# A change to a kernel

A Trainium2 kernel in raw Bass. Each change is traced through the code before it is run; then its result is given, and at the end why.

## The inputs

From the reference program:

~~~python
kernel_name = 'mk_gnn_preln_d4_gnn_r8_3b8757'
~~~

The reference program's inputs, by name, type and shape:

~~~text
x: float32 [12500, 32]
src: int32 [400000]
dst: int32 [400000]
edge_attr_3: float32 [400000, 3]
edge_attr_32: float32 [400000, 32]
edge_attr_5: float32 [400000, 5]
edge_weight1: float32 [400000, 1]
L1_gnn_Wq: float32 [32, 32]
L1_gnn_Wk: float32 [32, 32]
L1_gnn_Wv: float32 [32, 32]
L1_gnn_Wo: float32 [32, 32]
L2_gnn_W: float32 [32, 32]
L3_gnn_W: float32 [6, 8, 8]
~~~

## The kernel

This version passes the check below. Parts that the changes do not touch are left out, as marked.

~~~python
from contextlib import ExitStack
import math
import numpy as np
import concourse.bass as bass
from concourse import mybir
F32 = mybir.dt.float32
I32 = mybir.dt.int32
I16 = mybir.dt.int16
BF16 = mybir.dt.bfloat16
F32R = mybir.dt.float32r
ALU = mybir.AluOpType
ACT = mybir.ActivationFunctionType
AX_X = mybir.AxisListType.X
P = 128
D = 32
G = 4
J = 25
CH = D * J
RING = 5
# ... lines 20 to 22 left out
BIG = 1.0e30
# ... lines 24 to 30 left out
START = 1
HALF = CH // 2
M_COL, Z_COL = D, D + D // 2
LAYER3_TERMS = [(0, 0), (0, 1)] + [(c, i) for c in (1, 2, 3) for i in (2, 3, 4)] + [(c, 5) for c in range(4, 9)]
def gnn_kernel(nc, x_in, src_c, src_pe, dst_c, dst_w, pattern_c, sh_c, wq, wk, wv, wo, w2, w3,
               c_ones, c_tri, c_group, c_iota, c_half, c_sel, c_expand, c_coupling, c_target, out):
    KT = x_in.shape[1]
    NCH = src_c.shape[0]
    TURNS = NCH // RING
    PIECES = KT // PT
    N_PAD = KT * P
    GE = NCH * CH
    E = G * GE
    PC = PT * D
    H1 = KT // H0
    KEYS = PE_MAX * (NCH + 2)
    assert NCH % RING == 0 and KT % PT == 0 and all(sum(PE_COLS[l]) % b[l] == 0 for l in range(LAYERS) for b in (TILE_BUFS, BIT_BUFS))
    assert all(len(set(PE_COLS[l])) == 1 and PE_COLS[l][0] % TILE_BUFS[l] == 0 for l in range(LAYERS))
    h_table = nc.dram_tensor("h_table", [N_PAD, D], F32, kind="Internal").ap()
# ... lines 50 to 55 stand in the diff
    sums_chunks = sums.rearrange("(c p j) f -> c p (j f)", p=P, j=J)
    attn_chunks = attn.rearrange("(c p j) f -> c p (j f)", p=P, j=J)
    with ExitStack() as ctx:
        def sb(name, shape, dt=F32):
            return ctx.enter_context(nc.sbuf_tensor(name, shape, dt))
        def sem(name):
            return ctx.enter_context(nc.semaphore(name))
        def sems(name, n=RING):
            return [sem(f"{name}{r}") for r in range(n)]
        xs = sb("xs", [P, KT, D])
        end_row = sb("end_row", [P, KT], I32)
        begin_row = sb("begin_row", [P, KT], I32)
        part_mask = sb("part_mask", [P, 4, KT])
        part_mean = sb("part_mean", [P, 4, KT])
        counts = sb("counts", [P, KT])
        border = sb("border", [P, 3, 2 * D])
        ln = sb("ln", [P, 4, PT])
        aw = sb("aw", [P, 6, PT])
        idx = sb("idx", [P, RING, J], I32)
        first_idx = sb("first_idx", [G, 1], I32)
        first_q = sb("first_q", [G, D])
# ... lines 77 to 82 stand in the diff
        keys = sb("keys", [P, RING, PE_MAX * P], I16)
        h0_of = sb("h0_of", [P, KEYS], I16)
        h0_mask = sb("h0_mask", [P, PE_MAX, H0])
        tile_rows = sb("tile_rows", [P, H0 * D])
        target = sb("target", [P, H1, 2], I16)
        one_hots = [sb(f"one_hot{b}", [P, H1, P], F32R) for b in range(max(TILE_BUFS))]
        bit_hots = [sb(f"bit_hot{b}", [P, H1, P], BF16)[:, :, :] for b in range(2)]
        work = sb("work", [P, 14, CH])
        (hT, qT, keep, qh, prod, u, d, Z, ph, O, mz_m, mz, nb, s_sb) = (work[:, k, :] for k in range(14))
        one_hot_lo = work[:, 5:7, :].rearrange("p a c -> p (a c)").bitcast(BF16).rearrange("p (j n) -> p j n", n=P)
        one_hot_hi = work[:, 7:9, :].rearrange("p a c -> p (a c)").bitcast(BF16)[:, 0:J * KT]\
            .rearrange("p (j n) -> p j n", n=KT)
# ... lines 95 to 101 stand in the diff
        weighted = [qT, qh, prod]
        bit_hots.append(nb[:, 0:H1 * P // 2].bitcast(BF16).rearrange("p (h n) -> p h n", n=P))
        spare = work[:, 13, 6 * PC - 3 * CH:CH]
        dst_t = spare[:, 0:RING * J].bitcast(I32).rearrange("p (r j) -> p r j", j=J)
        dst_parts = spare[:, RING * J:RING * J + 2 * J].bitcast(I32).rearrange("p (a j) -> p a j", j=J)
        dst_pairs = spare[:, RING * J + 2 * J:RING * J + 4 * J].bitcast(I16).rearrange("p (a j b) -> p a j b", j=J, b=2)
        part_bias = hT[:, 0:4 * KT].rearrange("p (a k) -> p a k", k=KT)
        ones, tri = mx[:, 0:P], mx[:, P:2 * P]
        group_ones = sb("group_ones", [P, P])
        iota = sb("iota", [P, P], I16)
        half = sb("half", [P, 3])
        sel = sb("sel", [P, SH, P], BF16)
# ... lines 114 to 122 left out
        eps = sb("eps", [P, 1])
# ... lines 124 to 131 left out
        early = work[:, 2:10, :].rearrange("p a c -> p (a c)")[:, 0:6 * KEYS].rearrange("p (a k) -> p a k", a=3)
        src_i, src_f = [early[:, k, :].bitcast(I32) for k in (0, 1)], [early[:, k, :] for k in (2, 1)]
        key_i16 = stage(P, -(-KEYS // 2)).bitcast(I16)[:, 0:KEYS]
        bd_q = sb("bd_q", [P, P])
        bd_vo = sb("bd_vo", [P, P])
        bd_w2 = sb("bd_w2", [P, P])
        bd_t = sb("bd_t", [P, SH, P])
        banks = [ctx.enter_context(nc.psum_tensor(f"bank{b}", [P, 512], F32)) for b in range(6)]
        bcast = banks[0:3]
        tile_banks = banks[3:6] + banks[0:2]
        node_ps = banks[5]
        acc = ctx.enter_context(nc.psum_tensor("acc", [P, 2, 512], F32))
        consts_loaded, weights_loaded, x_loaded = sem("consts_loaded"), sem("weights_loaded"), sem("x_loaded")
        zeros_ready, q_zeroed = sem("zeros_ready"), sem("q_zeroed")
        idx_loaded, dwin_loaded, edge_loaded = sems("idx_loaded"), sems("dwin_loaded"), sems("edge_loaded")
        dst_loaded = sems("dst_loaded")
        rows_gathered = [sems(f"rows_gathered{a}_") for a in range(2)]
# ... lines 149 to 157 stand in the diff
        shT_ready = sem("shT_ready")
        bcast_ready, weighted_ready, weighted_used = sems("bcast_ready", 3), sems("weighted_ready", 3), sems("weighted_used", 3)
        msg_copied = sem("msg_copied")
        mask_made = sem("mask_made")
        step = sem("step")
        h_ready, h_stored = sem("h_ready"), sems("h_stored", 2)
        q_ready, q_stored, q_scattered = sem("q_ready"), sem("q_stored"), sem("q_scattered")
        first_loaded, first_gathered, first_stored = sem("first_loaded"), sem("first_gathered"), sem("first_stored")
        node_index_ready, node_gathered = sem("node_index_ready"), sems("node_gathered", PIECES)
        border_loaded = sem("border_loaded")
        prep_lhs, prep_ps = sem("prep_lhs"), sem("prep_ps")
        var_ready, std_ready = sem("var_ready"), sem("std_ready")
        part_in, part_exp = sem("part_in"), sem("part_exp")
        mix_in, mix_ps, mix_out = sem("mix_in"), sem("mix_ps"), sem("mix_out")
        x_ready, x_stored = sem("x_ready"), sem("x_stored")
        block = ctx.enter_context(nc.Block())
        def use(l, t, more=0):
            return t + (l * TURNS + 1 + more)
# ... lines 176 to 193 left out
        def chunk_no(l, t, r, more=0):
            return t * RING + (l * NCH + r + 1 + more)
        @block.sync
        def _(sp):
# ... lines 198 to 208 left out
            sp.wait_ge(zeros_ready, 1)
            for g in range(G):
# ... lines 211 to 218 left out
                store_h(q)
            sp.wait_ge(keys_ready, 1)
            sp.dma_start(key_rows.rearrange("c k -> (c k)").rearrange("(p n) -> p n", p=P), key_i16).then_inc(keys_stored, 16)
            def load_keys(l, t, chunk):
                n = PE_COLS[l][chunk % RING] * P
                c = bass.ds(chunk if t is None else t * RING + chunk, 1)
                sp.dma_start(keys[:, chunk % RING, 0:n], key_rows[c, PE_MAX * P - n:PE_MAX * P].broadcast_to([P, n]))\
                    .then_inc(keys_loaded[chunk % RING], 16)
            for l in range(LAYERS):
                if l == 0:
# ... lines 229 to 234 stand in the diff
                    for r in range(RING):
# ... lines 236 to 245 stand in the diff
                            sp.dma_start(dst_t[:, r, :], dst_c[c].rearrange("o p j -> (o p) j")).then_inc(dst_loaded[r], 16)
                        if l == 1:
                            sp.wait_ge(first_stored, 16)
                            sp.wait_ge(edge_used[r], t + START)
                            sp.dma_start(edge_in[:, r, :], q_chunks[c].rearrange("o p c -> (o p) c")).then_inc(edge_loaded[r], 16)
                        if l == 3:
                            sp.wait_ge(edge_used[r], t + (TURNS + START))
                            sp.dma_start(edge_in[:, r, 0:J * SH], sh_c[c].rearrange("o p c -> (o p) c")).then_inc(edge_loaded[r], 16)
                        sp.wait_ge(one_hot_made, tile_no(one_hot_base, l, t, first_tile(l, max(r - 2, 0)) + START))
                        load_keys(l, t, r + 2)
                if l == 3:
                    sp.wait_ge(edge_used[0], 2 * TURNS + START)
                    sp.dma_start(edge_in[:, 0, 0:J * SH], sh_c[NCH]).then_inc(edge_loaded[0], 16)
                for r in range(RING):
                    sp.wait_ge(outs_stored[r], 16 * (l + 1) * TURNS + START)
                if l == 1:
                    last = attn_chunks[NCH - 1:NCH, D - 1:3 * D:D, (J - 1) * 2 * D:J * 2 * D]
                    sp.dma_start(border[:, :, :], last.broadcast_to([P, 3, 2 * D])).then_inc(border_loaded, 16)
                else:
                    last = sums_chunks[NCH - 1:NCH, D - 1:3 * D:D, (J - 1) * D:J * D]
                    sp.dma_start(border[:, :, 0:D], last.broadcast_to([P, 3, D])).then_inc(border_loaded, 16)
# ... lines 267 to 278 left out
        def _(pool):
            for l in range(LAYERS):
                if l == 1:
                    pool.wait_ge(q_zeroed, 16 * TURNS)
                    for q in range(PIECES):
                        pool.wait_ge(q_ready, q + 1)
                        for k in range(q * PT, (q + 1) * PT):
                            nc.gpsimd.indirect_dma_start(
                                out=q_edges[:, :], out_offset=bass.IndirectOffsetOnAxis(ap=begin_row[:, k:k + 1], axis=0),
# ... lines 288 to 290 left out
                    nc.gpsimd.indirect_dma_start(
                        out=first_q[:, :], out_offset=None, in_=q_table[:, :],
                        in_offset=bass.IndirectOffsetOnAxis(ap=first_idx[:, :], axis=0)).then_inc(first_gathered, 16)
# ... lines 294 to 298 left out
                with pool.Fori(0, TURNS) as t:
                    for r in range(RING):
                        pool.wait_ge(rows_used[r], use(l, t, START - 1))
                        pool.wait_ge(idx_loaded[r], use(l, t) * 16)
                        pool.sem_inc(chunk_begun, 1)
                        for j in range(J - PE_COLS[l][r]):
                            nc.gpsimd.indirect_dma_start(
                                out=rows[:, r, j * D:(j + 1) * D], out_offset=None, in_=h_table[:, :],
                                in_offset=bass.IndirectOffsetOnAxis(ap=idx[:, r, j:j + 1], axis=0)).then_inc(rows_gathered[l % 2][r], 16)
                if l == 0:
                    pool.wait_ge(node_index_ready, 1)
                for r in range(RING):
                    pool.wait_ge(outs_stored[r], 16 * (l + 1) * TURNS + START)
                table, width = (attn, 2 * D) if l == 1 else (sums, D)
                for k in range(KT):
                    nc.gpsimd.indirect_dma_start(
                        out=node_rows[:, k * width:(k + 1) * width], out_offset=None, in_=table[:, :],
# ... lines 316 to 322 stand in the diff
                nc.scalar.activation(ln[:, 2, :], ln[:, 1, :], ACT.Sqrt, bias=eps[:, :], scale=1.0 / D).then_inc(std_ready, 1)
            def mix_copy(n, scale):
                act.wait_ge(mix_ps, n + 1)
                nc.scalar.activation(nT[:, 1, :], node_ps[:, 0:PC], ACT.Copy, scale=scale).then_inc(mix_out, 1)
            def store(l, t, r, chunks, width):
                act.wait_ge(outs_ready[r], use(l, t))
                act.dma_start(chunks[bass.ds(t * RING + r, 1)].rearrange("o p c -> (o p) c"),
                              outs[:, r, 0:width]).then_inc(outs_stored[r], 16)
            def cast_one_hot(l, t, i):
                act.wait_ge(one_hot_made, tile_no(one_hot_base, l, t, i + 1 + START))
                nc.scalar.activation(one_hots[i % TILE_BUFS[l]][:, :, :], bit_hots[i % BIT_BUFS[l]], ACT.Copy).then_inc(one_hot_cast, 1)
            def cast_first(l):
                for i in range(PE_COLS[l][0] + TILE_BUFS[l]):
                    cast_one_hot(l, None, i)
            def cast_next(l, t, r, which):
                for i in tiles(l, r + 1, which):
                    cast_one_hot(l, t, i + TILE_BUFS[l])
            for q in range(PIECES):
                std(q)
            act.wait_ge(zeros_ready, 1)
            cast_first(0)
            with act.Fori(0, TURNS) as t:
# ... lines 345 to 350 stand in the diff
                std(PIECES + q)
                mix_copy(q, float(D) ** -0.5)
            cast_first(1)
# ... lines 354 to 361 stand in the diff
                    act.wait_ge(rise_ready, n)
                    nc.scalar.activation(d, rise, ACT.Relu, scale=-1.0).then_inc(p_in, 1)
                    nc.scalar.activation(u, rise, ACT.Relu).then_inc(decay_in, 1)
                    act.wait_ge(p_in, n)
                    nc.scalar.activation(d, d, ACT.Exp, scale=-1.0).then_inc(p_ready, 1)
                    act.wait_ge(decay_in, n)
                    nc.scalar.activation(u, u, ACT.Exp, scale=-1.0).then_inc(decay_ready, 1)
                    nc.scalar.activation(mz_m, mx[:, 1:CH + 1], ACT.Copy, scale=half[:, 0:1]).then_inc(mz_m_ready, 1)
                    cast_next(1, t, r, range(2, PE_MAX))
                    store(1, t, r, attn_chunks, 2 * CH)
# ... lines 372 to 377 left out
            with act.Fori(0, TURNS) as t:
                for r in range(RING):
                    cast_next(2, t, r, range(PE_MAX))
                    store(2, t, r, sums_chunks, CH)
# ... lines 382 to 385 left out
            with act.Fori(0, TURNS) as t:
                for r in range(RING):
                    cast_next(3, t, r, range(PE_MAX))
                    act.wait_ge(weighted_used[2], t * (6 * RING) + (6 * r + 6 + START))
                    nc.scalar.activation(s_sb.rearrange("p (a c) -> p a c", a=2), acc[:, :, 0:HALF], ACT.Copy).then_inc(msg_copied, 1)
                    store(3, t, r, sums_chunks, CH)
        @block.tensor
        def _(pe):
            for s in weighted_used:
                pe.sem_inc(s, START)
# ... lines 396 to 421 left out
            with pe.Fori(0, NCH) as c:
                gather_next(0, c, range(2))
                pe.wait_ge(one_hot_ready, c + (1 + START))
                pe.wait_ge(counts_added, c + START)
# ... lines 426 to 430 left out
            pe.wait_ge(counts_added, NCH + START)
# ... lines 432 to 439 left out
            with pe.Fori(0, NCH) as c:
                gather_next(1, c, range(PE_COLS[1][0]))
                pe.wait_ge(prod_ready, c + 1)
                pe.wait_ge(score_copied, c + START)
# ... lines 444 to 450 left out
            with pe.Fori(0, NCH) as c:
# ... lines 452 to 454 left out
            def spread(c, n):
                pe.wait_ge(weighted_ready[n % 3], c * 6 + (n // 3 + START))
# ... lines 457 to 461 left out
            def couple(c, n):
                pe.wait_ge(weighted_ready[n % 3], c * 6 + (n // 3 + 1 + START))
                if n == 0:
                    pe.wait_ge(msg_copied, c + START)
# ... lines 466 to 468 left out
            with pe.Fori(0, NCH) as c:
                gather_next(3, c, range(1))
                for n in range(3):
                    spread(c, n)
                gather_next(3, c, range(1, TILE_BUFS[3]))
                for n in range(2 * SH):
                    couple(c, n)
                    if n == SH - 2:
                        gather_next(3, c, range(TILE_BUFS[3], PE_COLS[3][0]))
                    if n + 3 < 2 * SH:
# ... lines 479 to 485 stand in the diff
                steps[0] += 1
                ins.then_inc(step, 1)
                v.wait_ge(step, steps[0])
            def by_edge(ap):
                return ap.rearrange("p (i j) -> p j i", j=J)
            def pairs(ap):
                return ap.rearrange("p a (n b) -> p a n b", b=2)
# ... lines 493 to 500 stand in the diff
            nc.vector.memset(bd_t[:, :, :], 0.0)
            link(nc.vector.memset(counts[:, :], 0.0))
            def layer_norm(n, q):
                x = xs[:, q * PT:(q + 1) * PT, :]
                xc = nt[:, 0, :].rearrange("p (k f) -> p k f", f=D)
                sq = nt[:, 1, :].rearrange("p (k f) -> p k f", f=D)
                link(nc.vector.reduce_sum(ln[:, 0, :], x, axis=AX_X))
                link(nc.vector.tensor_scalar(ln[:, 0, :], ln[:, 0, :], -1.0 / D, None, ALU.mult))
                link(nc.vector.tensor_tensor(xc, x, spread_over(ln[:, 0, :], D), ALU.add))
                link(nc.vector.tensor_tensor(sq, xc, xc, ALU.mult))
# ... lines 511 to 516 left out
                nc.vector.scalar_tensor_tensor(out=h.rearrange("p (k f) -> p k f", f=D), in0=xc, scalar=0.0,
                                               in1=spread_over(ln[:, 3, :], D), op0=ALU.max, op1=ALU.mult).then_inc(h_ready, 1)
# ... lines 519 to 529 left out
            link(nc.vector.tensor_scalar(src_f[1], src_f[0], 1.0 / H0, 0.5 / H0 - 0.5, ALU.mult, ALU.add))
            link(nc.vector.tensor_scalar(src_f[1], src_f[1], 2.0 ** 23 + 2.0 ** 22, None, ALU.add))
            link(nc.vector.tensor_scalar(src_f[1], src_f[1], -(2.0 ** 23 + 2.0 ** 22), None, ALU.add))
            link(nc.vector.scalar_tensor_tensor(out=src_f[0][:, KEYS:2 * KEYS], in0=src_f[1][:, KEYS:2 * KEYS], scalar=-float(H0),
                                                in1=src_f[0][:, KEYS:2 * KEYS], op0=ALU.mult, op1=ALU.add))
# ... lines 535 to 537 left out
            nc.vector.scalar_tensor_tensor(out=key_i16, in0=src_f[1][:, 0:KEYS], scalar=float(P), in1=src_f[0][:, 0:KEYS],
                                           op0=ALU.mult, op1=ALU.add).then_inc(keys_ready, 1)
            def make_one_hot(l, t, i):
# ... lines 541 to 545 left out
                nc.vector.tensor_tensor(pairs(bit_hots[i % BIT_BUFS[l]]),
                                        pairs(keys[:, chunk % RING, q * P:(q + 1) * P].unsqueeze(1)).broadcast_to(by_pair),
                                        target[:, :, :].unsqueeze(2).broadcast_to(by_pair), ALU.is_equal).then_inc(one_hot_made, 1)
            def mask_h0(l, t, chunk):
                n = PE_COLS[l][chunk % RING]
                at = chunk * PE_MAX + PE_MAX - n
                of = h0_of[:, bass.ds(at if t is None else t * (RING * PE_MAX) + at, n)]
                nc.vector.tensor_tensor(h0_mask[:, 0:n, :], of.unsqueeze(2).broadcast_to([P, n, H0]),
                                        iota[:, 0:H0].unsqueeze(1).broadcast_to([P, n, H0]), ALU.is_equal).then_inc(mask_made, 1)
            def pick(l, t, i):
                (chunk, q), b = place(l, i), i % TILE_BUFS[l]
                if q == 0:
                    mask_h0(l, t, chunk)
                    v.wait_ge(mask_made, (t * RING if t is not None else 0) + (l * (NCH + 1) + chunk + 1))
# ... lines 560 to 562 left out
                nc.vector.tensor_tensor(tile_rows[:, :].rearrange("p (h f) -> p h f", f=D),
                                        tile_banks[b][:, 0:H0 * D].rearrange("p (h f) -> p h f", f=D),
                                        spread_over(h0_mask[:, q, :], D), ALU.mult).then_inc(tile_used, 1)
# ... lines 566 to 581 left out
            v.wait_ge(weights_loaded, (5 + G) * 16)
# ... lines 583 to 589 left out
            for n, m in ((0, 0), (1, 2)):
                last = nc.vector.tensor_copy(w_t_wide[:, n, :].rearrange("p (g f) -> p g f", g=G),
                                             w_t[:, m:m + 1, :].broadcast_to([D, G, D]))
            last.then_inc(prep_lhs, 1)
            v.wait_ge(prep_ps, 1)
            for g in range(G):
# ... lines 596 to 599 left out
            seen = set()
            for n, (c, i) in enumerate(LAYER3_TERMS):
                to = t_tmp[:, :] if c in seen else t_sum[:, c, :]
                link(nc.vector.tensor_tensor(to, w3_full[:, i, :], coupling[:, n, :], ALU.mult))
                if c in seen:
                    link(nc.vector.tensor_tensor(t_sum[:, c, :], t_sum[:, c, :], t_tmp[:, :], ALU.add))
                seen.add(c)
            for g in range(G):
                q = slice(D * g, D * g + D)
# ... lines 609 to 620 stand in the diff
                    def then(ins, r=r, at=at, t=t):
# ... lines 622 to 628 stand in the diff
                    then(nc.vector.tensor_copy(dst_pairs[:, :, :, :], dst_parts[:, :, :].unsqueeze(3).broadcast_to([P, 2, J, 2])))
                    for to, of, n in ((one_hot_lo, 0, P), (one_hot_hi, 1, KT)):
                        last = nc.vector.tensor_tensor(pairs(to), dst_pairs[:, of, :, :].unsqueeze(2).broadcast_to([P, J, n // 2, 2]),
                                                       pairs(iota[:, 0:n].unsqueeze(1)).broadcast_to([P, J, n // 2, 2]), ALU.is_equal)
                    last.then_inc(one_hot_ready, 1)
                    pick_next(0, t, r, range(2))
                    wait_rows(0, t, r)
                    v.wait_ge(edge_loaded[r], use(0, t) * 16)
                    nc.vector.tensor_tensor(prod, rows[:, r, :], edge_in[:, r, :], ALU.mult).then_inc(rows_used[r], 1)
                    pick_next(0, t, r, range(2, 3))
# ... lines 639 to 646 stand in the diff
                    pick_next(0, t, r, range(5, PE_MAX))
                    v.wait_ge(counts_ready, chunk_no(0, t, r))
                    v.wait_ge(counts_added, t * RING + (r + START))
                    nc.vector.tensor_tensor(counts[:, :], counts[:, :], acc[:, 0, 0:KT], ALU.add).then_inc(counts_added, 1)
                    assert at[0] == per_chunk
            steps[0] += NCH * per_chunk
            v.wait_ge(prep_ps, 2)
            A = [work[:, k, 0:KT] for k in (2, 3, 4, 5, 6, 7, 8, 9)]
            end, begin, e, grp, a, b, ne, no = A
            link(nc.vector.tensor_copy(b, acc[:, 1, 0:KT]))
            link(nc.vector.memset(a, 1.0))
            link(nc.vector.tensor_tensor_scan(e, a, b, 0.0, ALU.mult, ALU.add))
            link(nc.vector.tensor_tensor(e, e, b, ALU.subtract))
            link(nc.vector.tensor_tensor(end, e, acc[:, 0, 0:KT], ALU.add))
            link(nc.vector.tensor_tensor(begin, end, counts[:, :], ALU.subtract))
            link(nc.vector.tensor_scalar(ne, counts[:, :], 0.5, None, ALU.is_ge))
            link(nc.vector.tensor_copy(part_mask[:, 0, :], ne))
            for g in range(3):
                link(nc.vector.tensor_scalar(a, begin, float((g + 1) * GE) - 0.5, None, ALU.is_lt))
                link(nc.vector.tensor_scalar(b, end, float((g + 1) * GE) + 0.5, None, ALU.is_gt))
                link(nc.vector.tensor_tensor(part_mask[:, g + 1, :], a, b, ALU.mult))
            link(nc.vector.tensor_scalar(a, counts[:, :], 1.0, None, ALU.max))
            link(nc.vector.reciprocal(b, a))
            link(nc.vector.tensor_tensor(part_mean[:, :, :], part_mask[:, :, :],
                                         b.unsqueeze(1).broadcast_to([P, 4, KT]), ALU.mult))
            def row_of(edge):
                link(nc.vector.tensor_scalar(grp, edge, float(GE) - 0.5, None, ALU.is_gt))
                for g in range(2, G):
                    link(nc.vector.tensor_scalar(a, edge, float(g * GE) - 0.5, None, ALU.is_gt))
                    link(nc.vector.tensor_tensor(grp, grp, a, ALU.add))
                link(nc.vector.scalar_tensor_tensor(out=edge, in0=grp, scalar=-float(GE), in1=edge, op0=ALU.mult, op1=ALU.add))
                link(nc.vector.tensor_scalar(a, edge, 1.0 / CH, 0.5 / CH - 0.5, ALU.mult, ALU.add))
                link(nc.vector.tensor_scalar(a, a, 2.0 ** 23 + 2.0 ** 22, None, ALU.add))
                link(nc.vector.tensor_scalar(a, a, -(2.0 ** 23 + 2.0 ** 22), None, ALU.add))
                link(nc.vector.scalar_tensor_tensor(out=edge, in0=a, scalar=float((G - 1) * CH), in1=edge, op0=ALU.mult, op1=ALU.add))
                link(nc.vector.scalar_tensor_tensor(out=edge, in0=grp, scalar=float(CH), in1=edge, op0=ALU.mult, op1=ALU.add))
# ... lines 683 to 688 left out
            link(nc.vector.tensor_scalar(no, no, float(P), float(E), ALU.mult, ALU.add))
            link(nc.vector.tensor_scalar(no, no, half[:, 2:3], None, ALU.add))
            link(nc.vector.tensor_tensor(a, begin, no, ALU.subtract))
            link(nc.vector.tensor_tensor(a, a, ne, ALU.mult))
# ... lines 693 to 699 left out
            def parts_sum(rows_of_piece, weights):
                link(nc.vector.tensor_tensor(agg, rows_of_piece, spread_over(weights[:, 0, :], D), ALU.mult))
                for g in range(3):
                    link(nc.vector.tensor_tensor(part, spread_over(weights[:, g + 1, :], D),
                                                 border[:, g:g + 1, 0:D].broadcast_to([P, PT, D]), ALU.mult))
# ... lines 705 to 715 left out
                    v.wait_ge(border_loaded, 16 * (l + 1))
                    v.wait_ge(one_hot_cast, one_hot_base[l + 1])
                v.wait_ge(node_gathered[q], 16 * PT * (l + 1))
                return xs[:, q * PT:(q + 1) * PT, :], slice(q * PT, (q + 1) * PT)
            for q in range(PIECES):
                x, ks = node_start(0, q)
                parts_sum(piece(q), part_mean[:, :, ks])
                add_h(agg, q)
                link(nc.vector.tensor_tensor(x, x, agg, ALU.add))
                layer_norm(PIECES + q, q)
# ... lines 726 to 735 stand in the diff
                    def then(ins, r=r, at=at, t=t):
                        at[0] += 1
# ... lines 738 to 754 stand in the diff
                    then(nc.vector.tensor_tensor(rise, mx[:, 0:CH], nb, ALU.add))
                    nc.vector.tensor_tensor(rise, s_sb, rise, ALU.subtract).then_inc(rise_ready, 1)
                    pick_next(1, t, r, range(2, PE_MAX))
# ... lines 758 to 766 stand in the diff
                    v.wait_ge(outs_stored[r], t * 16 + (1 * TURNS * 16 + START))
                    row = outs[:, r, :].rearrange("p (j f) -> p j f", j=J)
                    then(nc.vector.transpose(row[:, :, 0:D], by_edge(O)))
                    nc.vector.transpose(row[:, :, D:2 * D], by_edge(mz)).then_inc(outs_ready[r], 1)
                    assert at[0] == per_chunk1
            steps[0] += NCH * per_chunk1
            link(nc.vector.tensor_scalar(part_bias, part_mask[:, :, :], BIG, -BIG, ALU.mult, ALU.add))
            for q in range(PIECES):
                x, ks = node_start(1, q)
                at_m, at_z = piece(q, 2 * D, D)[:, :, 0], piece(q, 2 * D, D)[:, :, Z_COL - M_COL]
                w, top, z = aw[:, 0:4, :], aw[:, 4, :], aw[:, 5, :]
                link(nc.vector.tensor_tensor(w[:, 0, :], at_m, part_mask[:, 0, ks], ALU.mult))
                link(nc.vector.tensor_tensor(w[:, 0, :], w[:, 0, :], part_bias[:, 0, ks], ALU.add))
                link(nc.vector.tensor_copy(top, w[:, 0, :]))
                for g in range(3):
                    link(nc.vector.scalar_tensor_tensor(out=w[:, g + 1, :], in0=part_mask[:, g + 1, ks], scalar=border[:, g, M_COL:M_COL + 1],
                                                        in1=part_bias[:, g + 1, ks], op0=ALU.mult, op1=ALU.add))
                    link(nc.vector.tensor_tensor(top, top, w[:, g + 1, :], ALU.max))
                nc.vector.tensor_tensor(w, w, top.unsqueeze(1).broadcast_to([P, 4, PT]), ALU.subtract).then_inc(part_in, 1)
                v.wait_ge(part_exp, q + 1)
                link(nc.vector.tensor_tensor(w, w, part_mask[:, :, ks], ALU.mult))
                link(nc.vector.tensor_tensor(z, w[:, 0, :], at_z, ALU.mult))
                for g in range(3):
                    link(nc.vector.scalar_tensor_tensor(out=z, in0=w[:, g + 1, :], scalar=border[:, g, Z_COL:Z_COL + 1], in1=z,
                                                        op0=ALU.mult, op1=ALU.add))
                link(nc.vector.tensor_scalar(z, z, Z_EPS, None, ALU.add))
                link(nc.vector.reciprocal(top, z))
                link(nc.vector.tensor_tensor(w, w, top.unsqueeze(1).broadcast_to([P, 4, PT]), ALU.mult))
                parts_sum(piece(q, 2 * D), w)
                link(mixed(PIECES + q, nt[:, 0, :], nt[:, 1, :]))
                add_h(part, q)
# ... lines 798 to 812 stand in the diff
                    def then(ins, r=r, at=at, t=t):
# ... lines 814 to 820 stand in the diff
                    v.wait_ge(rows_used[r], use(2, t, START))
                    plain_chunk(2, t, r, hT, then)
                    assert at[0] == per_chunk2
            steps[0] += NCH * per_chunk2
            for q in range(PIECES):
                x, ks = node_start(2, q)
                parts_sum(piece(q), part_mask[:, :, ks])
# ... lines 828 to 834 stand in the diff
                r1 = (r + 1) % RING
                v.wait_ge(edge_loaded[r1], 16 * (2 * TURNS + 1) if t is None else (t + (2 * TURNS + 1 + (r + 1) // RING)) * 16)
                sh_f = edge_in[:, r1, 0:J * SH].rearrange("p (j c) -> p j c", c=SH)
                then(nc.vector.tensor_copy(sh3[:, :, 0:SH], sh_f))
                nc.vector.tensor_tensor(sh_rest, sh_f, sh3[:, :, 0:SH], ALU.subtract).then_inc(edge_used[r1], 1)
                v.wait_ge(edge_used[r1], TURNS + 1 + START if t is None else t + (TURNS + 1 + (r + 1) // RING + START))
                then(nc.vector.tensor_copy(sh3[:, :, SH:2 * SH], sh_rest))
                then(nc.vector.tensor_tensor(sh3[:, :, 2 * SH:3 * SH], sh_rest, sh3[:, :, SH:2 * SH], ALU.subtract))
                if t is not None:
                    v.wait_ge(bcast_ready[2], t * (6 * RING) + 6 * (r + 1))
                nc.vector.transpose(by_edge(shT), sh_parts).then_inc(shT_ready, 1)
            split_sh(None, -1, link)
# ... lines 847 to 853 stand in the diff
                    def then(ins, r=r, at=at, t=t):
                        at[0] += 1
                        ins.then_inc(step, 1)
# ... lines 857 to 863 stand in the diff
                        v.wait_ge(bcast_ready[n % 3], uses + 1)
                        v.wait_ge(weighted_used[n % 3], uses + START)
                        nc.vector.tensor_tensor(weighted[n % 3][:, 0:HALF], bcast[n % 3][:, 0:HALF],
                                                hT[:, (n % 2) * HALF:(n % 2 + 1) * HALF], ALU.mult).then_inc(weighted_ready[n % 3], 1)
                        if n in pick_after[(r + 1) % RING]:
                            pick_next(3, t, r, [pick_after[(r + 1) % RING].index(n)])
                    split_sh(t, r, then)
                    v.wait_ge(msg_copied, chunk_no(0, t, r, START))
                    plain_chunk(3, t, r, s_sb, then)
                    assert at[0] == per_chunk3
            steps[0] += NCH * per_chunk3
# ... lines 875 to 913 left out
def constants(KT):
# ... lines 915 to 936 left out
    return {
# ... lines 938 to 940 left out
        "c_iota": np.broadcast_to(p.astype(np.int16), (P, P)).copy(),
# ... lines 942 to 947 left out
_INS = ("x_in", "src_c", "src_pe", "dst_c", "dst_w", "pattern_c", "sh_c", "wq", "wk", "wv", "wo", "w2", "w3",
        "c_ones", "c_tri", "c_group", "c_iota", "c_half", "c_sel", "c_expand", "c_coupling", "c_target")
def laid_out(a):
    n, e = a["x"].shape[0], a["src"].shape[0]
    KT = -(-n // (P * PT)) * PT
    NCH = e // (G * CH)
    assert NCH * G * CH == e and NCH % RING == 0
    def by_chunk(edges):
        return edges.reshape(G, NCH, D, J, -1).transpose(1, 0, 2, 3, 4).reshape(NCH, P, -1)
    dst = a["dst"]
    before = np.concatenate([np.full(1, -1, dst.dtype), dst[:-1]]).reshape(G, NCH, CH)[:, :, :1]
    windows = np.concatenate([before, dst.reshape(G, NCH, CH)], axis=2).transpose(1, 0, 2)
# ... lines 960 to 962 left out
    pe_cols = np.concatenate([src_c, src_c, src_c])[0:NCH + 2, :, J - PE_MAX:J]
    src_pe = np.concatenate([pe_cols.transpose(0, 2, 1).reshape(P, -1), pe_cols.transpose(1, 0, 2).reshape(P, -1)], axis=1)
    x = np.concatenate([a["x"], np.zeros((KT * P - n, D), a["x"].dtype)])
    laid = {
        "x_in": x.reshape(KT, P, D).transpose(1, 0, 2),
        "src_c": src_c, "src_pe": src_pe, "dst_c": by_chunk(dst), "dst_w": windows,
# ... lines 969 to 973 left out
def kernel(**inputs):
# ... lines 975 to 979 left out
    args = [nc.dram_tensor(name, a.shape, mybir.dt.from_np(a.dtype), kind="ExternalInput").ap() for name, a in arrays.items()]
    args.append(nc.dram_tensor("out", arrays["x_in"].shape, F32, kind="ExternalOutput").ap())
# ... lines 982 to 985 left out
~~~

## The check

Each version is built for the chip and then run in the instruction-level simulator with its race detector on. The run must end, and the outputs must be finite and agree with the reference within bounds. A version can fail by a data race, a semaphore race, a deadlock, NaN or inf, wrong values, a read of memory that it has not written, or a refusal by the build. The simulator fills memory that was never written with NaN and refuses most reads of bytes that still belong to an earlier tile. The race detector takes semaphore waits and drains, with what follows from them, as order. Queue order serves between TensorE's matmuls and transposes, except in the row-tile case below; on another engine it does not order a compute instruction's write after an earlier compute instruction's read, whatever the distance. It also counts as data races, when nothing orders them, two engines on one PSUM bank and 32-partition quadrant, reads included; two matmuls from different row tiles of one tiling mode into one bank and quadrant; and two Pool instructions in which different Q7 cores both read or both write the same 16 partitions, the cores being counted from each operand's start partition. A wait on an engine's compute instruction covers its earlier compute instructions. Most reads of SBUF or PSUM bytes last written under another tensor's name are refused, padding included.

## Change 1, to the kernel above

~~~diff
--- before.py
+++ after.py
@@ -50,6 +50,7 @@
     q_table = nc.dram_tensor("q_table", [N_PAD, D], F32, kind="Internal").ap()
     q_edges = nc.dram_tensor("q_edges", [E + N_PAD, D], F32, kind="Internal").ap()
     key_rows = nc.dram_tensor("key_rows", [NCH + 2, PE_MAX * P], I16, kind="Internal").ap()
+    keep_rows = nc.dram_tensor("keep_rows", [NCH, G, CH], F32, kind="Internal").ap()
     sums = nc.dram_tensor("sums", [E, D], F32, kind="Internal").ap()
     attn = nc.dram_tensor("attn", [E, 2 * D], F32, kind="Internal").ap()
     q_chunks = q_edges[0:E, :].rearrange("(c p j) f -> c p (j f)", p=P, j=J)
@@ -77,6 +78,7 @@
         rows = sb("rows", [P, RING, CH])
         edge_in = sb("edge_in", [P, RING, CH])
         dwin = sb("dwin", [P, RING, CH + 1], I32)
+        keeps = [dwin[:, r, 0:CH].bitcast(F32) for r in range(RING)]
         outs = sb("outs", [P, RING, 2 * CH])
         node_rows = outs[:, :, :].rearrange("p r c -> p (r c)")
         h_parts = sb("h_parts", [P, 2, KT * D], F32R)
@@ -95,7 +97,6 @@
         node_work = work[:, 10:14, :].rearrange("p a c -> p (a c)")[:, 0:6 * PC].rearrange("p (a c) -> p a c", c=PC)
         h_new, nT, nt = node_work[:, 0:2, :], node_work[:, 2:4, :], node_work[:, 4:6, :]
         mx = sb("mx", [P, CH + 1])
-        carry = sb("carry", [P, 4])
         sh_parts, shT = u[:, 0:CH // 2].bitcast(BF16), u[:, CH // 2:CH].bitcast(BF16)
         sh_rest = d[:, 0:J * SH].rearrange("p (j c) -> p j c", c=SH)
         rise = qT
@@ -149,9 +150,10 @@
         chunk_begun = sem("chunk_begun")
         parts_ready, keys_ready, keys_stored, keys_loaded = sem("parts_ready"), sem("keys_ready"), sem("keys_stored"), sems("keys_loaded")
         one_hot_made, one_hot_cast, tile_ready, tile_used, picked = sem("one_hot_made"), sem("one_hot_cast"), sem("tile_ready"), sem("tile_used"), sem("picked")
-        rows_used, edge_used, keep_ready = sems("rows_used"), sems("edge_used"), sems("keep_ready")
+        rows_used, edge_used, keep_used = sems("rows_used"), sems("edge_used"), sems("keep_used")
         outs_ready, outs_stored = sems("outs_ready"), sems("outs_stored")
         one_hot_ready, counts_ready, counts_added = sem("one_hot_ready"), sem("counts_ready"), sem("counts_added")
+        keep_made, keep_stored = sem("keep_made"), sem("keep_stored")
         prod_ready, score_ready, score_copied, nb_ready = sem("prod_ready"), sem("score_ready"), sem("score_copied"), sem("nb_ready")
         decay_in, decay_ready, p_in, p_ready = sem("decay_in"), sem("decay_ready"), sem("p_in"), sem("p_ready")
         mx_ready, rise_ready, mz_m_ready = sem("mx_ready"), sem("rise_ready"), sem("mz_m_ready")
@@ -229,6 +231,8 @@
                     sp.wait_ge(keys_stored, 16)
                 else:
                     sp.wait_ge(one_hot_made, one_hot_base[l] + START)
+                if l == 1:
+                    sp.wait_ge(keep_stored, 16 * NCH + START)
                 load_keys(l, None, 0)
                 load_keys(l, None, 1)
                 with sp.Fori(0, TURNS) as t:
@@ -236,10 +240,16 @@
                         c = bass.ds(t * RING + r, 1)
                         sp.wait_ge(rows_used[r], use(l, t, START - 1))
                         sp.dma_start(idx[:, r, :], src_c[c].rearrange("o p j -> (o p) j")).then_inc(idx_loaded[r], 16)
-                        sp.wait_ge(keep_ready[r], use(l, t, START - 1))
-                        for g in range(G):
-                            sp.dma_start(dwin[D * g:D * g + D, r, :],
-                                         dst_w[c, g, :].broadcast_to([D, CH + 1])).then_inc(dwin_loaded[r], 16)
+                        if l == 0:
+                            sp.wait_ge(keep_made, t * RING + (r + 1))
+                            for g in range(G):
+                                sp.dma_start(dwin[D * g:D * g + D, r, :],
+                                             dst_w[c, g, :].broadcast_to([D, CH + 1])).then_inc(dwin_loaded[r], 16)
+                        else:
+                            sp.wait_ge(keep_used[r], use(l - 1, t, START - 1))
+                            for g in range(G):
+                                sp.dma_start(keeps[r][D * g:D * g + D, :],
+                                             keep_rows[c, g, :].broadcast_to([D, CH])).then_inc(dwin_loaded[r], 16)
                         if l == 0:
                             sp.dma_start(edge_in[:, r, :], pattern_c[c].rearrange("o p c -> (o p) c")).then_inc(edge_loaded[r], 16)
                             sp.wait_ge(one_hot_ready, t * RING + START)
@@ -316,7 +326,7 @@
                         in_offset=bass.IndirectOffsetOnAxis(ap=end_row[:, k:k + 1], axis=0)).then_inc(node_gathered[k // PT], 16)
         @block.scalar
         def _(act):
-            for s in (*outs_stored, score_copied, msg_copied):
+            for s in (*outs_stored, score_copied, msg_copied, keep_stored):
                 act.sem_inc(s, START)
             def std(n):
                 act.wait_ge(var_ready, n + 1)
@@ -345,6 +355,9 @@
                 act.dma_start(q_edges[bass.ds(t * (RING * P * J), RING * P * J), :].rearrange("(p r a) f -> p r (a f)", p=P, r=RING),
                               qT.unsqueeze(1).broadcast_to([P, RING, CH])).then_inc(q_zeroed, 16)
                 for r in range(RING):
+                    act.wait_ge(keep_made, t * RING + (r + 1 + RING))
+                    act.dma_start(keep_rows[bass.ds(t * RING + r, 1)].rearrange("o g c -> (o g) c"),
+                                  keep[0:P:D, :]).then_inc(keep_stored, 16)
                     cast_next(0, t, r, range(PE_MAX))
                     store(0, t, r, sums_chunks, CH)
             for q in range(PIECES):
@@ -354,8 +367,8 @@
             with act.Fori(0, TURNS) as t:
                 for r in range(RING):
                     n = chunk_no(0, t, r)
-                    act.wait_ge(keep_ready[r], use(1, t, START))
-                    nc.scalar.activation(nb, keep, ACT.Copy, scale=BIG, bias=-BIG).then_inc(nb_ready, 1)
+                    act.wait_ge(dwin_loaded[r], use(1, t) * (16 * G))
+                    nc.scalar.activation(nb, keeps[r], ACT.Copy, scale=BIG, bias=-BIG).then_inc(nb_ready, 1)
                     act.wait_ge(score_ready, n)
                     nc.scalar.activation(s_sb.rearrange("p (a c) -> p a c", a=2), acc[:, :, 0:HALF], ACT.Copy).then_inc(score_copied, 1)
                     cast_next(1, t, r, range(2))
@@ -479,7 +492,8 @@
                         spread(c, n + 3)
         @block.vector
         def _(v):
-            for s in (*rows_used, *keep_ready, *edge_used, *weighted_ready, one_hot_ready, one_hot_made, counts_added):
+            v.sem_inc(keep_made, RING)
+            for s in (*rows_used, *keep_used, *edge_used, *weighted_ready, one_hot_ready, one_hot_made, counts_added):
                 v.sem_inc(s, START)
             steps = [0]
             def link(ins):
@@ -493,8 +507,7 @@
             def spread_over(ap, n):
                 return ap.unsqueeze(2).broadcast_to([P, ap.shape[1], n])
             nc.vector.memset(bd_w2[:, :], 0.0)
-            link(nc.vector.memset(qT, 0.0))
-            nc.vector.memset(carry[:, :], 0.0).then_inc(zeros_ready, 1)
+            nc.vector.memset(qT, 0.0).then_inc(zeros_ready, 1)
             nc.vector.memset(eps[:, :], LN_EPS)
             nc.vector.memset(bd_q[:, :], 0.0)
             nc.vector.memset(bd_vo[:, :], 0.0)
@@ -609,12 +622,16 @@
                 last = nc.vector.tensor_copy(bd_t[q, :, q], t_sum[q, :, :])
             link(last)
             nc.vector.memset(aw[:, :, :], 0.0).then_inc(prep_lhs, 1)
-            def start_chunk(l, t, r):
-                v.wait_ge(dwin_loaded[r], use(l, t) * (16 * G))
-                nc.vector.tensor_tensor(keep, dwin[:, r, 1:CH + 1], dwin[:, r, 0:CH], ALU.is_equal).then_inc(keep_ready[r], 1)
+            def last_of(ap):
+                return ap[:, CH - 1:CH]
+            def make_keep(t, r):
+                v.wait_ge(dwin_loaded[r], use(0, t) * (16 * G))
+                v.wait_ge(keep_stored, t * (16 * RING) + (16 * r + START))
+                nc.vector.tensor_tensor(keep, dwin[:, r, 1:CH + 1], dwin[:, r, 0:CH], ALU.is_equal).then_inc(keep_made, 1)
+            link(nc.vector.memset(last_of(O), 0.0))
             pick_first(0)
             steps0 = steps[0]
-            per_chunk = 5
+            per_chunk = 4
             with v.Fori(0, TURNS) as t:
                 for r in range(RING):
                     at = [0]
@@ -622,7 +639,7 @@
                         at[0] += 1
                         ins.then_inc(step, 1)
                         v.wait_ge(step, t * (RING * per_chunk) + (steps0 + r * per_chunk + at[0]))
-                    start_chunk(0, t, r)
+                    make_keep(t, r)
                     v.wait_ge(dst_loaded[r], use(0, t) * 16)
                     nc.vector.tensor_scalar(dst_parts[:, 0, :], dst_t[:, r, :], P - 1, None, ALU.bitwise_and)
                     then(nc.vector.tensor_scalar(dst_parts[:, 1, :], dst_t[:, r, :], P.bit_length() - 1, None, ALU.logical_shift_right))
@@ -639,8 +656,7 @@
                     v.wait_ge(rows_used[r], use(0, t, START))
                     then(nc.vector.transpose(by_edge(hT), prod))
                     pick_next(0, t, r, range(3, 4))
-                    then(nc.vector.tensor_tensor_scan(O, keep, hT, carry[:, 3:4], ALU.mult, ALU.add))
-                    then(nc.vector.tensor_copy(carry[:, 3:4], O[:, CH - 1:CH]))
+                    then(nc.vector.tensor_tensor_scan(O, keep, hT, last_of(O), ALU.mult, ALU.add))
                     pick_next(0, t, r, range(4, 5))
                     v.wait_ge(outs_stored[r], t * 16 + (0 * TURNS * 16 + START))
                     nc.vector.transpose(outs[:, r, 0:CH], by_edge(O)).then_inc(outs_ready[r], 1)
@@ -726,10 +742,11 @@
                 mixed(q, h_new[:, (PIECES + q) % 2, :], node_rows[:, q * PC:(q + 1) * PC]).then_inc(q_ready, 1)
                 v.wait_ge(q_ready, q + 1)
             nc.vector.memset(mx[:, 0:1], -BIG)
-            link(nc.vector.memset(carry[:, :], 0.0))
+            for total in (qh, Z, O):
+                link(nc.vector.memset(last_of(total), 0.0))
             pick_first(1)
             steps1 = steps[0]
-            per_chunk1 = 10
+            per_chunk1 = 8
             with v.Fori(0, TURNS) as t:
                 for r in range(RING):
                     at = [0]
@@ -738,17 +755,17 @@
                         ins.then_inc(step, 1)
                         v.wait_ge(step, t * (RING * per_chunk1) + (steps1 + r * per_chunk1 + at[0]))
                     n = chunk_no(0, t, r)
-                    start_chunk(1, t, r)
                     wait_rows(1, t, r)
                     nc.vector.transpose(by_edge(hT), rows[:, r, :]).then_inc(rows_used[r], 1)
                     v.wait_ge(edge_loaded[r], use(1, t) * 16)
                     nc.vector.transpose(by_edge(qT), edge_in[:, r, :]).then_inc(edge_used[r], 1)
                     v.wait_ge(edge_used[r], t + (1 + START))
-                    then(nc.vector.tensor_tensor_scan(qh, keep, qT, carry[:, 0:1], ALU.mult, ALU.add))
+                    v.wait_ge(dwin_loaded[r], use(1, t) * (16 * G))
+                    then(nc.vector.tensor_tensor_scan(qh, keeps[r], qT, last_of(qh), ALU.mult, ALU.add))
                     nc.vector.tensor_tensor(prod, qh, hT, ALU.mult).then_inc(prod_ready, 1)
-                    then(nc.vector.tensor_copy(carry[:, 0:1], qh[:, CH - 1:CH]))
                     pick_next(1, t, r, range(2))
                     v.wait_ge(nb_ready, n)
+                    v.sem_inc(keep_used[r], 1)
                     v.wait_ge(score_copied, chunk_no(0, t, r, START))
                     nc.vector.tensor_tensor_scan(mx[:, 1:CH + 1], nb, s_sb, mx[:, 0:1], ALU.add, ALU.max).then_inc(mx_ready, 1)
                     v.wait_ge(mx_ready, n)
@@ -758,9 +775,8 @@
                     v.wait_ge(decay_ready, n)
                     v.wait_ge(p_ready, n)
                     then(nc.vector.tensor_tensor(ph, d, hT, ALU.mult))
-                    then(nc.vector.tensor_tensor_scan(Z, u, d, carry[:, 1:2], ALU.mult, ALU.add))
-                    then(nc.vector.tensor_tensor_scan(O, u, ph, carry[:, 2:3], ALU.mult, ALU.add))
-                    then(nc.vector.tensor_copy(carry[:, 1:3], work[:, 7:10:2, CH - 1]))
+                    then(nc.vector.tensor_tensor_scan(Z, u, d, last_of(Z), ALU.mult, ALU.add))
+                    then(nc.vector.tensor_tensor_scan(O, u, ph, last_of(O), ALU.mult, ALU.add))
                     v.wait_ge(mz_m_ready, n)
                     then(nc.vector.tensor_copy(mx[:, 0:1], mx[:, CH:CH + 1]))
                     then(nc.vector.scalar_tensor_tensor(out=mz, in0=Z, scalar=half[:, 1:2], in1=mz_m, op0=ALU.mult, op1=ALU.add))
@@ -798,15 +814,16 @@
                 link(nc.vector.tensor_tensor(x, x, agg, ALU.add))
                 layer_norm(2 * PIECES + q, q)
             def plain_chunk(l, t, r, messages, then):
-                then(nc.vector.tensor_tensor_scan(O, keep, messages, carry[:, 3:4], ALU.mult, ALU.add))
-                then(nc.vector.tensor_copy(carry[:, 3:4], O[:, CH - 1:CH]))
+                v.wait_ge(dwin_loaded[r], use(l, t) * (16 * G))
+                then(nc.vector.tensor_tensor_scan(O, keeps[r], messages, last_of(O), ALU.mult, ALU.add))
+                v.sem_inc(keep_used[r], 1)
                 v.wait_ge(outs_stored[r], t * 16 + (l * TURNS * 16 + START))
                 nc.vector.transpose(outs[:, r, 0:CH], by_edge(O)).then_inc(outs_ready[r], 1)
                 v.wait_ge(outs_ready[r], use(l, t))
-            link(nc.vector.memset(carry[:, :], 0.0))
+            link(nc.vector.memset(last_of(O), 0.0))
             pick_first(2)
             steps2 = steps[0]
-            per_chunk2 = 2
+            per_chunk2 = 1
             with v.Fori(0, TURNS) as t:
                 for r in range(RING):
                     at = [0]
@@ -814,7 +831,6 @@
                         at[0] += 1
                         ins.then_inc(step, 1)
                         v.wait_ge(step, t * (RING * per_chunk2) + (steps2 + r * per_chunk2 + at[0]))
-                    start_chunk(2, t, r)
                     pick_next(2, t, r, range(PE_MAX))
                     wait_rows(2, t, r)
                     nc.vector.transpose(by_edge(hT), rows[:, r, :]).then_inc(rows_used[r], 1)
@@ -828,7 +844,7 @@
                 link(mixed(2 * PIECES + q, nt[:, 0, :], nt[:, 1, :]))
                 link(nc.vector.tensor_tensor(x, x, part, ALU.add))
                 layer_norm(3 * PIECES + q, q)
-            link(nc.vector.memset(carry[:, :], 0.0))
+            link(nc.vector.memset(last_of(O), 0.0))
             sh3 = sh_parts.rearrange("p (j c) -> p j c", c=D)
             link(nc.vector.memset(sh_parts, 0.0))
             def split_sh(t, r, then):
@@ -847,7 +863,7 @@
             pick_first(3)
             pick_after = [[(2 * SH * (k + 1)) // (n + 1) for k in range(n)] for n in PE_COLS[3]]
             steps3 = steps[0]
-            per_chunk3 = 5
+            per_chunk3 = 4
             with v.Fori(0, TURNS) as t:
                 for r in range(RING):
                     at = [0]
@@ -857,7 +873,6 @@
                         v.wait_ge(step, t * (RING * per_chunk3) + (steps3 + r * per_chunk3 + at[0]))
                     wait_rows(3, t, r)
                     nc.vector.transpose(by_edge(hT), rows[:, r, :]).then_inc(rows_used[r], 1)
-                    start_chunk(3, t, r)
                     v.wait_ge(rows_used[r], use(3, t, START))
                     for n in range(2 * SH):
                         uses = t * (6 * RING) + (6 * r + n // 3)
~~~

### Trace

1. Hunks, in order.
 - DRAM `keep_rows` [NCH, G, CH] is added.
 - `keeps` are F32 views of the first CH columns of the `dwin` slots; `carry` goes.
 - `keep_ready` becomes `keep_used`; `keep_made` and `keep_stored` are new.
 - SP waits for `keep_stored` before layer 1. It loads `dwin` in layer 0 and `keeps` in layers 1-3.
 - ACT stores `keep[0:P:D, :]` per layer 0 chunk. In layer 1 it builds `nb` from `keeps[r]`.
 - Vector seeds `keep_made` with 5; the `zeros_ready` increment moves to the `qT` memset.
 - `start_chunk` becomes `make_keep`, in layer 0 only.
 - The scans take their seed from the last column of `qh`, `Z`, `O`.
 - Step counts go 5→4, 10→8, 2→1, 5→4.

2. Do the step counts match? Layer 0 has `then` on dst_parts, dst_pairs, the hT transpose and the O scan: 4. Layer 1 has qh, rise, ph, Z, O, mx, mz and the row transpose: 8. Layer 2 has the scan: 1. Layer 3 has three in `split_sh` plus the scan: 4. All four agree.

3. `dwin` reuse in layer 0. SP waits `keep_made >= t*RING + (r + 1)`. At t=0 that is 1 to 5, met by the seed 5. At t=1, r=0 it is 6, which is chunk 0's `make_keep`, the reader of slot 0. On the last turn, slot 4 needs 5(TURNS-1)+5, the same slot's previous reader. Ordered.

4. `keep` reuse inside layer 0. Chunk c waits `keep_stored >= 16c + 1`. c=0 needs the START; c=1 needs 17, store 0 landed; the last, c=NCH-1, needs 16(NCH-1)+1, so only stores through NCH-2. ACT issues store c after `keep_made` reaches c+6, so two stores never share the count in flight. The O scan reads `keep` after several `then` waits, and is itself waited on before the next overwrite. Within the loop this holds.

5. Can layer 0 deadlock? ACT issues store c before `cast_next` and `store` of c. Vector's chunk c+1 needs only store c complete. ACT's wait for c+1 comes after `outs_ready` of c, which Vector gives without needing chunk c+1. No cycle appears in the printed waits.

6. SP into layer 1: `sp.wait_ge(keep_stored, 16 * NCH + START)` covers all stores, so `keep_rows` is written before it is read. Each store followed its `make_keep`, so `dwin` is free for the `keeps` loads too. Afterwards `keep_used[r]` must reach t+(l-1)*TURNS+1: 1 at the start, and one increment per turn per layer. In layer 1 the increment follows the waited qh scan and `nb_ready`; in `plain_chunk` it follows the waited scan. Being a sequencer instruction does no harm, since the reads were waited for beforehand.

7. ACT's `nb` write lost its `keep_ready` wait. Could it overwrite `nb` while Vector still reads it? The last read is `then(tensor_tensor(rise, mx[:, 0:CH], nb, ...))`, completed before `rise_ready`, and ACT waits for `rise_ready` in the same chunk before moving on. For chunk 0 the node stage used work 10-13. ACT first passes `cast_first(1)`, which waits for layer 1's `one_hot_made`; its keys are loaded only for layer 1 and `pick_first(1)` stands after the node stage. The body of `pick_first` is left out, but this placement supports the order.

8. Do the seed columns survive? `O` is work 9, `Z` work 7, `qh` work 3. `one_hot_hi` covers work 7 and 8, so in layer 0 only `O` needs to survive, and it does. Layers 2 and 3 keep their own sum in `O`; `weighted` touches qT, qh and prod. Each layer memsets the column under `link` before use. The first scan therefore reads written zeros. The scan's seed is a pointer scalar lying in its own output. The last output column is written last, after the seed's use, so the values come out as with `carry`.

9. `zeros_ready` on the `qT` memset: the ACT DMA of `qT` waits for exactly that instruction. SP's loads of `w2` into `bd_w2` lie behind the same semaphore. This closes.

10. What happens to `keep` after the last layer 0 chunk? `keep` is `work[:, 2, :]`. After the loop Vector runs `A = [work[:, k, 0:KT] for k in (2, ...)]`, whose first name is `end`, then `tensor_tensor(end, e, acc[:, 0, 0:KT], ALU.add)`. That writes work[:, 2, 0:KT] on all 128 partitions. Store NCH-1 reads `keep[0:P:D, :]`, that is partitions 0, 32, 64, 96, all CH columns. The bytes overlap in columns 0 to KT-1.

11. Is this write after that DMA read? Vector's last `keep_stored` wait is the one in `make_keep` for c=NCH-1, which reaches store NCH-2 only. After the loop it waits `prep_ps >= 2`, from TensorE, and on `step`. TensorE waits `counts_added`, which is Vector's own; its left-out lines are untouched and cannot name the new `keep_stored`. The only other waiter is SP before layer 1's keys, and Vector first depends on that in `pick_first(1)`, after the node stage. ACT never waits for `keep_stored`.

12. Could another ACT event carry it? `one_hot_cast` after the store shows that the DMA was issued, not that it finished reading. The Trainium skill's DMA page says that the full completion increment is what shows the data landed, and that completion is not FIFO per issuing engine. Even the last `outs_stored` is not awaited by Vector before `end`. So nothing orders the final keep store's read before the `end` write. Before the change no DMA read `keep`, so no such wait was needed.

13. Ranking: the counts, ring reuse, seeds and layer 1 handover all close. The unordered pair in step 12 exists on every schedule, since it is a missing edge rather than a matter of timing. It is met before layer 1 starts. The forecast is a data race between the last `keep_rows` store and the `end` write on `work[:, 2, 0:KT]`.

Verdict before the run: it fails with a data race (chance of passing: 12 in 100).

### Result

The version failed with a data race.

~~~text
RaceCondition: Single-core race (core 0)
WRITE(work) without proper synchronization with prior op READ(work) that updates keep_stored to 2001, but this WRITE only waited on keep_stored >= 1985. The prior op is SDMA packets on HWDGE queue of Activation (qActDynamicHW) engines 0,1,2,3 (#273 on engine 0).
Prior Instruction I-4131 : ACT DMACopy out=[dt.float32@keep_rows_set:R[Activation_tmp_4129][[800, 4], [1, 800]], R64[Activation_bcreg1_lo:Activation_bcreg1_hi]] in=[dt.float32@work_set+1600:[[358400, 4], [1, 800]], R64[Activation_bcreg1_lo:Activation_bcreg1_hi]] queue=qActDynamicHW mode=Copy oob_is_err=True cce_op=AluOpType.bypass single_packet=False ant_dge_precooked=False  update:S[keep_stored]+=16
Current Instruction I-6514 : DVE TensorTensor wait:S[step]>=583 out=[dt.float32@work_set+1600:[[11200, 128], [1, 98]]] in=[dt.float32@work_set+3200:[[11200, 128], [1, 98]], dt.float32@acc_set:[[1024, 128], [1, 98]]] op=AluOpType.add  update:S[step]++1
~~~

## Trying a fix

Steps 10 to 12 found it. I-4131 is the last `keep_rows` store, reaching 2001 = 16·125 + 1; I-6514 is the `end` add, covered only to 1985. Vector has to wait for the full 16 * NCH + START before it reuses `work[:, 2, :]`.

~~~diff
--- before.py
+++ after.py
@@ -668,4 +668,5 @@
             steps[0] += NCH * per_chunk
             v.wait_ge(prep_ps, 2)
+            v.wait_ge(keep_stored, 16 * NCH + START)
             A = [work[:, k, 0:KT] for k in (2, 3, 4, 5, 6, 7, 8, 9)]
             end, begin, e, grp, a, b, ne, no = A
~~~

The wait asks for 2001, the same count that SP awaits, so every read of `keep` is over before `end` is written. ACT issues the last store once `keep_made` reaches 130, which Vector has given inside its loop, so no cycle arises. No step count or space changes. The remaining risk is a fault in layers 1 to 3, which the run had not reached; their handovers of `keeps` and seed columns close on the printed lines. Chance of passing: 86 in 100.

The patched version passed the check.

The pass confirms that waiting for 2001 removes the reported race and that no other fault was hidden behind it in the simulator; the patched version was not run on a chip. The patch cures the fault. It gives up the overlap of the last keep store with the four instructions before the `end` add, where the wait could also stand. "close on the printed lines" is too strong: `pick_first` is left out.

## Why change 1 failed

The rule that decides the case comes from the Trainium skill's DMA page: the full completion increment is what shows that a DMA is done, and an intermediate value does not. Before the change the layer 0 reader of `keep` was Vector's own O scan, and its `then` wait protected the later `end` write.

A chip could be harmed (not run): if the write came early, some of the first 98 columns of the four rows stored for the last chunk could hold `end` values, and layers 1 to 3 would load them. No printed line enforces a safe distance.

The trace in hindsight. Steps 10 to 12 decided it and hold. Step 7 rested on the unprinted body of `pick_first`, step 9 on the unprinted loads of `w2`, and step 11 on the unprinted TensorE lines and `prep_ps`. The message settles step 11, since it shows that no left-out wait carried the last store to this write. Step 8 assumed that the scan takes its seed before its last column is written; the patched version keeps that form and passes, which settles it for the simulator only.

To carry over. When a new DMA reads a scratch buffer inside a loop guarded by waits one store behind, check that every write to those bytes after the loop, under any alias, is ordered after the final store's read, as by a wait for its full count, on its own engine or carried from another.
